# A change to a kernel

A Trainium2 kernel in raw Bass. Each change is traced through the code before it is run; then its result is given, and at the end why.

## The inputs

The reference program's inputs, by name, type and shape:

~~~text
x: float32 [32, 128, 128]
condB_deltat: float32 [32]
itok_B_0_6: int32 [32]
L0_cond_amplitudes: float32 [64]
L0_cond_frequencies: float32 [64]
L0_ffn_weight: float32 [128, 128]
L0_ffn_aux_weight1: float32 [128, 128]
L0_ffn_aux_weight2: float32 [128, 128]
L0_ffn_bias: float32 [128]
L1_cond_down_w: float32 [8, 128, 128]
L1_cond_down_b: float32 [8, 128]
L1_cond_up_w: float32 [8, 128, 128]
L1_cond_up_b: float32 [8, 128]
L1_cond_ln_g: float32 [8, 128]
L1_cond_ln_b: float32 [8, 128]
L1_ffn_Wr: float32 [8, 128]
L1_ffn_br: float32 [8]
L1_ffn_W1: float32 [8, 512, 128]
L1_ffn_b1: float32 [8, 512]
L1_ffn_W2: float32 [8, 128, 512]
L1_ffn_b2: float32 [8, 128]
~~~

## The kernel

This version passes the check below. Parts that the changes do not touch are left out, as marked.

~~~python
from contextlib import ExitStack
import concourse.bass as bass
from concourse import mybir
P = 128
BATCHES = 32
TOKENS = BATCHES * P
EXPERTS = 8
PROFILES = 8
FF = 512
CHUNKS = FF // P
GB = 4
GROUPS = BATCHES // GB
GN = GB * P
PART = 2 * GB
PITCH = TOKENS + P
# ... lines 16 to 21 stand in the diff
ID = 2 * P
NO_TOKEN = float(1 << 20)
CW = 260
# ... lines 25 to 35 left out
SP, PE, DVE = mybir.EngineType.SP, mybir.EngineType.PE, mybir.EngineType.DVE
ROUND = 1.5 * 2.0 ** 23
def adaln_moe(nc, xT, w0, bias0, waves, prof, cond, wr, br, w1, w2, b2, out):
    rows_d = nc.dram_tensor("expert_rows", (DUMMY + P, ROW), F32).ap()
    out_rows = out.rearrange("b s d -> (b s) d")
    with ExitStack() as ctx:
        def sb(name, shape, dt=F32):
            return ctx.enter_context(nc.sbuf_tensor(name, shape, dt))
        def sem(name):
            return ctx.enter_context(nc.semaphore(name))
# ... lines 46 to 57 left out
        ident = sb("ident", [P, P])
        swap = sb("swap", [P, P])
        before = sb("before", [P, P], BF16)
# ... lines 61 to 69 left out
        ang, turns, red, cosr, sin_t, cos_t, amp_t = (trig[:, i, :] for i in range(7))
        cs = sb("cs", [P, 2, BATCHES])
        rot_c = sb("rot_c", [P, 2, GB, P])
        rot = sb("rot", [P, 2, GB, P])
# ... lines 74 to 81 left out
        stats = sb("stats", [P, 2, GB, 6])
# ... lines 83 to 89 left out
        first = sb("first", [P, GB])
# ... lines 91 to 94 left out
        slot = sb("slot", [P, BATCHES], I32)
# ... lines 96 to 105 left out
        pastw = sb("pastw", [1, TILES, EXPERTS])
        tsum = sb("tsum", [1, TILES])
        esum = sb("esum", [1, TILES])
        pad_row = sb("pad_row", [1, EXPERTS], I32)
        tile_e = sb("tile_e", [1, TILES], I32)
        tile_r = sb("tile_r", [1, TILES], I32)
        rows = sb("rows", [P, 3, ROW])
        ids = sb("ids", [P, 6], I32)
        zero_i = sb("zero_i", [P, 1], I32)
        tileT = sb("tileT", [P, 3, P])
# ... lines 116 to 134 stand in the diff
        d_small = sem("d_small")
        d_x = [sem(f"d_x{g}") for g in range(GROUPS)]
        d_cond = [sem(f"d_cond{g}") for g in range(GROUPS)]
        d_experts = sem("d_experts")
        d_scatter = sem("d_scatter")
        d_late = sem("d_late")
# ... lines 141 to 147 stand in the diff
        s_wp = sem("s_wp")
        s_wpc = sem("s_wpc")
        s_chain = sem("s_chain")
        s_red = sem("s_red")
        s_amp = sem("s_amp")
        s_cs = sem("s_cs")
# ... lines 154 to 159 stand in the diff
        s_h = sem("s_h")
        s_tanh = sem("s_tanh")
        s_x1T = sem("s_x1T")
# ... lines 163 to 165 left out
        s_zc = sem("s_zc")
        s_y = sem("s_y")
        s_yc = sem("s_yc")
# ... lines 169 to 173 left out
        s_yhat = sem("s_yhat")
        s_nT = sem("s_nT")
        s_nTc = sem("s_nTc")
        s_nr = sem("s_nr")
        s_nrc = sem("s_nrc")
# ... lines 179 to 189 left out
        s_tiles = sem("s_tiles")
# ... lines 191 to 196 left out
        s_hloc = sem("s_hloc")
        s_hhic = sem("s_hhic")
        s_out = sem("s_out")
        s_res = sem("s_res")
        s_taken = sem("s_taken")
        s_resid = sem("s_resid")
        PICKS = 5
        N_CONST = 18
        N_ALL = N_CONST + 1
        block = ctx.enter_context(nc.Block(no_gpsimd_drain=True))
        def loaded(engine, table, first, high, n=3):
            at = slice(first, first + n) if isinstance(first, int) else bass.ds(first, n)
            return nc.values_load_multi_w_load_instructions(
                table[0:1, at], engines=(engine,), min_val=0, max_val=high,
# ... lines 211 to 221 stand in the diff
            sp.dma_start(prof_s[:, :], prof.rearrange("(a n) -> a n", a=1)).then_inc(d_prof, 16)
            sp.dma_start(x1T[:, 0, :], xT[:, 0:GN]).then_inc(d_x[0], 16)
            sp.dma_start(x1T[:, 1, :], xT[:, GN:2 * GN]).then_inc(d_x[1], 16)
            sp.wait_ge(d_prof, 16)
            for g in range(GROUPS):
                profiles = nc.values_load_multi_w_load_instructions(
                    prof_s[0:1, g * GB:(g + 1) * GB], engines=(SP,), min_val=0, max_val=PROFILES - 1)[1]
                for b, p in enumerate(profiles, g * GB):
# ... lines 230 to 233 left out
            sp.dma_start(w1_s[:, :, 0:EB], w1).then_inc(d_experts, 16)
            sp.dma_start(w1_s[:, :, EB:EW], b2.partition_broadcast(P)).then_inc(d_experts, 16)
            sp.dma_start(w2_s[:, :, :, :], w2).then_inc(d_experts, 16)
            def load_rows(k, r):
                sp.dma_start(rows[:, k, :], rows_d[bass.ds(r, P), :]).then_inc(d_rows[k], 16)
            sp.wait_ge(s_tiles, 1)
            starts = loaded(SP, tile_r, 0, DUMMY)
            sp.wait_ge(d_scatter, 16 * SOONER * GB)
            for t in range(3):
                load_rows(t, starts[t])
            def slot_free(tiles_done):
                sp.wait_ge(s_tT, tiles_done)
                sp.wait_ge(s_taken, tiles_done)
                sp.wait_ge(s_resid, tiles_done)
# ... lines 248 to 266 left out
            sp.wait_ge(s_tiles, 2)
            sp.wait_ge(d_late, 16 * (BATCHES - SOONER * GB))
# ... lines 269 to 272 left out
        def _(pool):
# ... lines 274 to 287 left out
            def amplitudes(part):
                at = slice(part * PART, (part + 1) * PART)
                pool.tensor_tensor(amp_t[:, at], amp_s.broadcast_to((P, PART)), delta_s[:, at], ALU.pow)\
                    .then_inc(s_amp, 1)
            def cos_part(g):
                pool.wait_ge(s_cs, 2 * (g * GB // PART + 1))
                if g >= 2:
                    pool.wait_ge(s_rot, GB * (g - 1))
                pool.tensor_tensor(rot_c[:, g % 2, :, :], ident[:, :].unsqueeze(1).broadcast_to((P, GB, P)),
                                   cs[:, 0, g * GB:(g + 1) * GB].unsqueeze(2).broadcast_to((P, GB, P)),
                                   ALU.mult).then_inc(s_rotc, 1)
# ... lines 299 to 302 left out
            def routing_constants():
                pool.affine_select(out=before[:, :], in_=before[:, :], compare_op=ALU.is_gt, fill=0.0, base=0,
                                   pattern=[[1, P]], channel_multiplier=-1).then_inc(s_const, 1)
                pool.memset(pad[:, ID:ID + 1].bitcast(I32), int(NO_TOKEN)).then_inc(s_const, 1)
                pool.iota(falling[:, :, :], pattern=[[0, GB], [-1, EXPERTS]], base=EXPERTS, channel_multiplier=0,
                          allow_small_or_imprecise_dtypes=True).then_inc(s_const, 1)
                pool.iota(area[:, :], pattern=[[PITCH, EXPERTS]], base=0, channel_multiplier=0,
                          allow_small_or_imprecise_dtypes=True).then_inc(s_const, 1)
                pool.iota(tau[:, :], pattern=[[1, TILES]], base=0, channel_multiplier=0,
                          allow_small_or_imprecise_dtypes=True).then_inc(s_const, 1)
                pool.iota(tau128[:, :], pattern=[[P, TILES]], base=0, channel_multiplier=0,
                          allow_small_or_imprecise_dtypes=True).then_inc(s_const, 1)
                pool.memset(payload[:, :, ID:ROW], 0.0).then_inc(s_const, 1)
                pool.memset(ones_8[:, :], 1.0).then_inc(s_const, 1)
                pool.memset(zero_i[:, :], 0).then_inc(s_const, 1)
                pool.wait_ge(s_const, N_CONST)
                pool.iota(payload[:, :, ID].bitcast(I32), pattern=[[P, BATCHES]], base=0, channel_multiplier=1)\
                    .then_inc(s_const, 1)
                pool.dma_start(rows_d[DUMMY:DUMMY + P, :], pad[:, :]).then_inc(d_dummy, 16)
            def add_x(g):
                pool.wait_ge(s_tanh, g + 1)
                pool.wait_ge(s_u, g + 1)
                pool.tensor_tensor(x1T[:, g, :], x1T[:, g, :], tanh_s[:, g % 2, :], ALU.add).then_inc(s_x1T, 1)
            def deviation(g):
                pool.wait_ge(s_var, g + 1)
                pool.tensor_tensor(rstd[:, g % 2, :], vareps[:, g % 2, :], neg_half[:, :], ALU.pow)\
                    .then_inc(s_rstd, 1)
            def scatter(g, batches=range(GB)):
                pool.wait_ge(s_slot, g + 1)
                pool.wait_ge(s_nrc, g + 1)
                pool.wait_ge(s_x1c, g + 1)
                pool.wait_ge(s_const, N_ALL)
                for b in (g * GB + i for i in batches):
                    pool.indirect_dma_start(
                        out=rows_d, out_offset=bass.IndirectOffsetOnAxis(ap=slot[:, b:b + 1], axis=0),
                        in_=payload[:, b, :], in_offset=None)\
                        .then_inc(d_scatter if g < SOONER else d_late, 16)
            last_token = pool.to_reg(TOKENS - 1)
            def take_ids(k, i, arrivals):
                pool.wait_ge(d_rows[k], arrivals)
                pool.tensor_tensor(ids[:, i:i + 1], rows[:, k, ID:ID + 1].bitcast(I32), zero_i[:, :], ALU.add)\
                    .then_inc(s_taken, 1)
            def store(k, i):
                pool.indirect_dma_start(
# ... lines 347 to 391 stand in the diff
            act.wait_ge(s_const, 6)
            nc.scalar.activation(warm[:, 0:1], neg_half[:, 0:1], ACT.Sin)
            act.dma_start(bias0_s[:, :], bias0.rearrange("(p a) -> p a", a=1)).then_inc(d_small, 16)
            act.dma_start(wr_s[:, :], wr).then_inc(d_small, 16)
            act.dma_start(br_s[:, :], br.partition_broadcast(P)).then_inc(d_small, 16)
            act.wait_ge(s_t1, 1)
            nc.scalar.activation(t1[:, :], ps_u[:, 0:P], ACT.Copy).then_inc(s_t1c, 1)
            act.wait_ge(s_wp, 1)
            nc.scalar.activation(wp[:, :], ps_h[:, 0:P], ACT.Copy).then_inc(s_wpc, 1)
            act.wait_ge(s_chain, 6)
# ... lines 402 to 407 stand in the diff
                    act.wait_ge(s_h, g - 1)
                nc.scalar.activation(u[:, g % 2, :], ps_u[:, :], ACT.Copy).then_inc(s_uc, 1)
            def tanh(g):
                act.wait_ge(s_h, g + 1)
                if g >= 2:
                    act.wait_ge(s_x1T, g - 1)
                nc.scalar.activation(tanh_s[:, g % 2, :], ps_h[:, :], ACT.Tanh, bias=bias0_s[:, 0:1])\
                    .then_inc(s_tanh, 1)
            def copy_x1(g):
                act.wait_ge(s_x1, g + 1)
                nc.scalar.activation(payload[:, g * GB:(g + 1) * GB, P:2 * P],
                                     ps_x1[:, :].rearrange("p (b d) -> p b d", b=GB), ACT.Copy).then_inc(s_x1c, 1)
            def relu_z(g):
                act.wait_ge(s_z, g + 1)
                if g >= 2:
                    act.wait_ge(s_y, g - 1)
                for b in range(g * GB, g * GB + GB):
                    op = nc.scalar.activation(zT[:, g % 2, cols(b)], ps_z[:, cols(b)], ACT.Relu,
                                              bias=cond_s[:, b, 2 * P:2 * P + 1])
                op.then_inc(s_zc, 1)
            def gain(g):
                act.wait_ge(s_nT, g + 1)
                if g >= 2:
                    act.wait_ge(s_log, g - 1)
                for b in range(g * GB, g * GB + GB):
                    op = nc.scalar.activation(xnT[:, g % 2, cols(b)], ps_n[:, cols(b)], ACT.Identity,
                                              scale=cond_s[:, b, 2 * P + 2:2 * P + 3],
                                              bias=cond_s[:, b, 2 * P + 3:2 * P + 4])
                op.then_inc(s_nTc, 1)
            def copy_xn(g):
                act.wait_ge(s_nr, g + 1)
                nc.scalar.activation(payload[:, g * GB:(g + 1) * GB, 0:P],
                                     ps_nr[:, :].rearrange("p (b d) -> p b d", b=GB), ACT.Copy).then_inc(s_nrc, 1)
            def copy_tile(k, tiles_done):
                act.wait_ge(s_tT, tiles_done)
                nc.scalar.activation(tileT[:, k, :], ps_t[:, k * P:(k + 1) * P], ACT.Copy).then_inc(s_tTc, 1)
            def relu_lo(k, tiles_done):
                act.wait_ge(s_hlo, tiles_done)
                for c in range(CHUNKS // 2):
                    op = nc.scalar.activation(hT[:, k, c * P:(c + 1) * P], ps_lo[:, c * P:(c + 1) * P],
# ... lines 448 to 465 stand in the diff
            relu_lo((TILES - 1) % 3, TILES)
        @block.tensor
        def _(pe):
            def keep_clock(bank_free, n):
                for _ in range(n):
                    nc.tensor.matmul(bank_free[:, 0:P], ones_b[:, :], ones_b[:, :], start=True, stop=True)
            pe.wait_ge(s_const, 6)
            keep_clock(ps_z, 24)
# ... lines 474 to 477 left out
            nc.tensor.matmul(ps_h[:, 0:P], w0_s[:, 0, :], t1[:, :], start=True, stop=True).then_inc(s_wp, 1)
            keep_clock(ps_z, 6)
            pe.wait_ge(s_wpc, 1)
            pe.wait_ge(s_const, 9)
            def mul_w(g):
# ... lines 483 to 491 left out
            def rotate(g):
                pe.wait_ge(s_uc, g + 1)
                pe.wait_ge(s_rot, GB * (g + 1))
                if g >= 1:
                    pe.wait_ge(s_tanh, g)
                for i in range(GB):
                    op = nc.tensor.matmul(ps_h[:, i * P:(i + 1) * P], u[:, g % 2, i * P:(i + 1) * P],
                                          rot[:, g % 2, i, :], start=True, stop=True)
                op.then_inc(s_h, 1)
            def turn_x1(g):
                pe.wait_ge(s_x1T, g + 1)
                if g >= 1:
                    pe.wait_ge(s_x1c, g)
                pe.wait_ge(s_uc, min(g + 2, GROUPS))
                for i in range(GB):
                    op = nc.tensor.transpose(ps_x1[:, i * P:(i + 1) * P], x1T[:, g, i * P:(i + 1) * P], ident[:, :])
                op.then_inc(s_x1, 1)
            def down(g):
                pe.wait_ge(d_cond[g], 16 * GB)
# ... lines 511 to 518 stand in the diff
                op.then_inc(s_z, 1)
            def up(g):
                pe.wait_ge(s_zc, g + 1)
                if g >= 1:
                    pe.wait_ge(s_yc, GB * g)
                for b in range(g * GB, g * GB + GB):
                    op = nc.tensor.matmul(ps_y[:, cols(b)], cond_s[:, b, P:2 * P], zT[:, g % 2, cols(b)],
                                          start=True, stop=True)
                op.then_inc(s_y, 1)
            def turn_y(g):
                pe.wait_ge(s_yc, GB * (g + 1))
                if g >= 2:
                    pe.wait_ge(s_yhat, g - 1)
                for i in range(GB):
                    op = nc.tensor.transpose(ps_yr[g % 2][:, i * P:(i + 1) * P], yT[:, g % 2, i * P:(i + 1) * P],
                                             ident[:, :])
                op.then_inc(s_yr, 1)
# ... lines 536 to 542 stand in the diff
                op.then_inc(s_nT, 1)
            def route(g):
                pe.wait_ge(s_nTc, g + 1)
                if g >= 1:
                    pe.wait_ge(s_slot, g)
                for i in range(GB):
# ... lines 549 to 557 stand in the diff
                op.then_inc(s_nr, 1)
            def prefix(g):
                pe.wait_ge(s_onehot, g + 1)
                pe.wait_ge(s_const, N_CONST)
# ... lines 562 to 574 left out
                if g in (SOONER - 1, GROUPS - 1):
                    pe.wait_ge(s_seen, g + 2)
                    op = nc.tensor.matmul(ps_cnt, ones_b[:, :], seen[:, (g + 1) % 2, :], start=True, stop=True,
                                          skip_group_check=True)
                op.then_inc(s_pre, 1)
# ... lines 580 to 585 stand in the diff
                for half, used, done in ((ps_lo, s_hloc, s_hlo), (ps_hi, s_hhic, s_hhi)):
                    if read is not None:
                        pe.wait_ge(used, read)
                    for c in range(CHUNKS // 2) if half is ps_lo else range(CHUNKS // 2, CHUNKS):
                        op = nc.tensor.matmul(half[:, c * P:(c + 1) * P], stage[:, k, c * P:(c + 1) * P],
                                              tileT[:, k, :], start=True, stop=True)
                    op.then_inc(done, 1)
            def output(k, e, tiles_ready, freed=None):
                pe.wait_ge(s_hloc, tiles_ready)
                pe.wait_ge(s_hhic, tiles_ready)
                if freed is not None:
                    pe.wait_ge(s_res, freed)
                for c in range(CHUNKS):
                    w2_e = w2_s[:, bass.ds(e, 1), c, :].rearrange("p a d -> p (a d)")
                    op = nc.tensor.matmul(ps_out[k][:, 0:P], hT[:, k, c * P:(c + 1) * P], w2_e,
# ... lines 601 to 637 stand in the diff
                        hidden((k + 1) % 3, j * 3 + (k + 2), j * 3 + (k + 1))
                        turn_tile((k + 2) % 3, j * 16 + (16 if k == 0 else 32))
# ... lines 640 to 646 stand in the diff
            hidden((TILES - 2) % 3, TILES - 1, TILES - 2)
            turn_tile((TILES - 1) % 3, 16 * (TILES // 3))
            output((TILES - 3) % 3, expert[0], TILES - 2, TILES - 5)
            hidden((TILES - 1) % 3, TILES, TILES - 1)
            output((TILES - 2) % 3, expert[1], TILES - 1, TILES - 4)
            output((TILES - 1) % 3, expert[2], TILES, TILES - 3)
        @block.vector
        def _(dve):
# ... lines 655 to 666 left out
            nc.vector.scalar_tensor_tensor(out=red, in0=turns, scalar=-TWO_PI_C, in1=ang,
                                           op0=ALU.mult, op1=ALU.add).then_inc(s_red, 1)
# ... lines 669 to 671 left out
            nc.vector.tensor_scalar(turns, red, -1.0, None, ALU.mult).then_inc(s_red, 1)
            dve.wait_ge(s_red, 3)
            nc.vector.tensor_tensor(ang, red, turns, ALU.max).then_inc(s_red, 1)
            dve.wait_ge(s_red, 4)
            nc.vector.tensor_scalar(cosr, ang, -1.0, 1.5707963267948966, ALU.mult, ALU.add).then_inc(s_chain, 1)
            dve.wait_ge(s_sin, 2)
            def tables(part):
                dve.wait_ge(s_amp, part + 1)
                for row, wave in enumerate((cos_t, sin_t)):
                    at = slice(part * PART, (part + 1) * PART)
                    nc.vector.tensor_tensor(cs[:, row, at], wave[:, at], amp_t[:, at], ALU.mult).then_inc(s_cs, 1)
            def build_rot(g, i):
# ... lines 684 to 691 stand in the diff
                b = g * GB + i
                nc.vector.scalar_tensor_tensor(out=rot[:, g % 2, i, :], in0=swap[:, :],
                                               scalar=cs[:, 1, b:b + 1], in1=rot_c[:, g % 2, i, :],
                                               op0=ALU.mult, op1=ALU.add).then_inc(s_rot, 1)
            def add_y(g, i):
# ... lines 697 to 702 left out
                nc.vector.scalar_tensor_tensor(out=yT[:, g % 2, cols(b)], in0=ps_y[:, cols(b)],
                                               scalar=cond_s[:, b, 2 * P + 1:2 * P + 2],
                                               in1=x1T[:, g, cols(b)], op0=ALU.add, op1=ALU.add).then_inc(s_yc, 1)
            def moments(g):
# ... lines 707 to 714 left out
            def add_eps(g):
                dve.wait_ge(s_mv, g + 1)
                nc.vector.tensor_scalar(vareps[:, g % 2, :], mv[:, g % 2, :, 1], EPS, None, ALU.add)\
                    .then_inc(s_var, 1)
            def normalise(g):
# ... lines 720 to 727 left out
                op.then_inc(s_yhat, 1)
            def wide(t):
                return t.unsqueeze(2).broadcast_to((P, GB, EXPERTS))
            def pick(g, part):
                if part == 0:
# ... lines 733 to 735 left out
                    nc.vector.tensor_tensor(logits[:, :, :], ps_log.rearrange("p (b e) -> p b e", b=GB),
                                            br_s[:, :].unsqueeze(1).broadcast_to((P, GB, EXPERTS)),
                                            ALU.add).then_inc(s_pick, 1)
# ... lines 739 to 754 left out
            def count(g, part):
# ... lines 756 to 763 left out
            def find_slot(g, part):
# ... lines 765 to 801 left out
            def sooner_tiles(part):
# ... lines 803 to 830 left out
                elif part == 6:
# ... lines 832 to 835 left out
                    nc.vector.tensor_tensor(tile_r[:, 0:SOON], tsum[:, 0:SOON], tau128[:, 0:SOON], ALU.add)\
                        .then_inc(s_tiles, 1)
            def later_tiles(part):
# ... lines 839 to 859 left out
                elif part == 8:
                    nc.vector.tensor_scalar(tile_r[:, SOON:TILES], tsum[:, 0:LATER], float(DUMMY), None, ALU.min)\
                        .then_inc(s_tiles, 1)
# ... lines 863 to 867 left out
            def stage_expert(k, e):
                nc.vector.tensor_scalar(stage[:, k, :], w1_s[:, bass.ds(e, 1), :].rearrange("p a f -> p (a f)"),
                                        1.0, None, ALU.mult).then_inc(s_stage, 1)
            def residual(k, arrivals, staged, freed=None):
                dve.wait_ge(d_rows[k], arrivals)
                dve.wait_ge(s_stage, staged)
                if freed is not None:
                    dve.wait_ge(s_res, freed)
                nc.vector.tensor_tensor(resid[:, k, :], rows[:, k, P:2 * P], stage[:, k, EB:EW], ALU.add)\
                    .then_inc(s_resid, 1)
            def relu_hi(k, tiles_done):
                dve.wait_ge(s_hhi, tiles_done)
                for c in range(CHUNKS // 2, CHUNKS):
# ... lines 881 to 931 stand in the diff
                between(0)
                if e is not None:
                    dve.wait_ge(s_hloc, t + 1)
                    dve.wait_ge(s_hhic, t + 1)
                    dve.wait_ge(s_resid, t + 1)
# ... lines 937 to 943 stand in the diff
            tables(0)
            dve.wait_ge(s_cs, 2)
            dve.wait_ge(s_const, 9)
            for i in range(GB):
                op = nc.vector.tensor_scalar(rot_c[:, 0, i, :], ident[:, :], cs[:, 0, i:i + 1], None, ALU.mult)
            op.then_inc(s_rotc0, 1)
            for i in range(GB):
# ... lines 951 to 998 stand in the diff
    from concourse import mybir as _mybir
    from concourse.bass_utils import run_bass_kernel_spmd as _run
    a = {k: np.asarray(v) for k, v in inputs.items()}
# ... lines 1002 to 1029 left out
~~~

## The check

Each version is built for the chip and then run in the instruction-level simulator with its race detector on. The run must end, and the outputs must be finite and agree with the reference within bounds. A version can fail by a data race, a semaphore race, a deadlock, NaN or inf, wrong values, a read of memory that it has not written, or a refusal by the build. The simulator fills memory that was never written with NaN and refuses most reads of bytes that still belong to an earlier tile. The race detector takes semaphore waits and drains, with what follows from them, as order. Queue order serves between TensorE's matmuls and transposes, except in the row-tile case below; on another engine it does not order a compute instruction's write after an earlier compute instruction's read, whatever the distance. It also counts as data races, when nothing orders them, two engines on one PSUM bank and 32-partition quadrant, reads included; two matmuls from different row tiles of one tiling mode into one bank and quadrant; and two Pool instructions in which different Q7 cores both read or both write the same 16 partitions, the cores being counted from each operand's start partition. A wait on an engine's compute instruction covers its earlier compute instructions. Most reads of SBUF or PSUM bytes last written under another tensor's name are refused, padding included.

## Change 1, to the kernel above

~~~diff
--- before.py
+++ after.py
@@ -16,6 +16,8 @@
 DUMMY = EXPERTS * PITCH
 TILES = TOKENS // P + EXPERTS - 1
 SOONER = 4
+OVERLAPPED = 5
+ACT_COS = 5
 SOON = SOONER * GB - EXPERTS + 1
 LATER = TILES - SOON
 ROW = 260
@@ -116,19 +118,19 @@
         stage = sb("stage", [P, 3, EW])
         hT = sb("hT", [P, 3, FF])
         resid = sb("resid", [P, 3, P])
-        res = sb("res", [P, 3, P])
+        res = sb("res", [P, 6, P])
         bank = [ctx.enter_context(nc.psum_tensor(f"bank{i}", [P, GN], F32)) for i in range(8)]
         ps_u, ps_h, ps_z, ps_y, ps_r = bank[0], bank[1], bank[2], bank[3], bank[7]
         ps_yr = (bank[4], bank[6])
         ps_n = bank[5]
-        ps_nr = ps_z
+        ps_nr = ps_n
         ps_x1 = ps_u
         ps_log = ps_r[:, 0:GB * EXPERTS]
         ps_pre = ps_r[:, 64:64 + GB * EXPERTS]
         ps_cnt = ps_r[:, 128:128 + EXPERTS]
-        ps_t = bank[3]
+        ps_t = bank[2]
         ps_lo, ps_hi = bank[0], bank[1]
-        ps_out = (bank[4], bank[6], bank[5])
+        ps_out = (bank[3], bank[4], bank[6])
         d_w0 = sem("d_w0")
         d_trig = sem("d_trig")
         d_prof = sem("d_prof")
@@ -141,7 +143,7 @@
         d_pads = sem("d_pads")
         d_dummy = sem("d_dummy")
         d_rows = [sem(f"d_rows{k}") for k in range(3)]
-        d_res = [sem(f"d_res{k}") for k in range(3)]
+        d_res = [sem(f"d_res{k}") for k in range(6)]
         s_const = sem("s_const")
         s_t1 = sem("s_t1")
         s_t1c = sem("s_t1c")
@@ -154,6 +156,7 @@
         s_sin = sem("s_sin")
         s_rotc0 = sem("s_rotc0")
         s_rotc = sem("s_rotc")
+        s_rotca = sem("s_rotca")
         s_rot = sem("s_rot")
         s_u = sem("s_u")
         s_uc = sem("s_uc")
@@ -211,11 +214,14 @@
                 skip_runtime_bounds_check_because="the table's values are in this range as they are made")[1]
         def cols(b):
             return slice(b % GB * P, b % GB * P + P)
-        def in_turn(lags):
-            for t in range(min(lags.values()), GROUPS + max(lags.values())):
-                for stage_name, lag in lags.items():
-                    if 0 <= t - lag < GROUPS:
-                        yield stage_name, t - lag
+        def in_turn(lags, tile_steps=()):
+            turns = [(g + lag, order, stage_name, g) for order, (stage_name, lag) in enumerate(lags.items())
+                     for g in range(GROUPS)]
+            turns += [(when, len(lags) + order, stage_name, t)
+                      for order, (stage_name, first, every, n) in enumerate(tile_steps)
+                      for t, when in ((t, first + every * t) for t in range(n))]
+            for _, _, stage_name, g in sorted(turns):
+                yield stage_name, g
         @block.sync
         def _(sp):
             sp.dma_start(waves_s[:, :], waves).then_inc(d_trig, 16)
@@ -347,45 +353,48 @@
                     out=out_rows, out_offset=bass.IndirectOffsetOnAxis(ap=ids[:, i:i + 1], axis=0),
                     in_=res[:, k, :], in_offset=None, bounds_check=last_token, oob_is_err=False)\
                     .then_inc(d_res[k], 16)
-            for stage_name, g in in_turn({"dev": 3, "cos": -2, "add": 0, "scatter": 5}):
-                if (stage_name, g) == ("scatter", GROUPS - 3):
-                    for t in range(3):
-                        take_ids(t, t, 16)
-                if stage_name == "cos" and g < 2 or stage_name == "scatter" and g > GROUPS - 3:
-                    continue
-                {"cos": cos_part, "add": add_x, "dev": deviation, "scatter": scatter}[stage_name](g)
-                if (stage_name, g) in (("add", 0), ("add", 1)):
-                    amplitudes(g + 2)
-                if (stage_name, g) == ("add", 2):
-                    routing_constants()
             def result_ready(t):
                 pool.wait_ge(s_res, t + 1)
                 pool.wait_ge(s_taken, t + 1)
-            take_ids(0, 3, 32)
-            scatter(GROUPS - 2, (0, 1))
-            result_ready(0)
-            store(0, 0)
-            scatter(GROUPS - 2, (2, 3))
-            take_ids(1, 4, 32)
-            result_ready(1)
-            store(1, 1)
-            take_ids(2, 5, 32)
-            scatter(GROUPS - 1)
-            result_ready(2)
-            store(2, 2)
-            with pool.Fori(0, (TILES - 6) // 6) as j:
+            def take_and_store(t):
+                result_ready(t)
+                if t >= 3:
+                    pool.wait_ge(d_res[(t - 3) % 6], 16 * ((t - 3) // 6 + 1))
+                take_ids((t + 3) % 3, (t + 3) % 6, 16 * ((t + 3) // 3 + 1))
+                store(t % 6, t % 6)
+            for stage_name, g in in_turn({"cos": -1.2, "add": 0.68, "dev": 1.82, "scatter0": 3.52, "scatter1": 3.96,
+                                          "scatter2": 4.13, "scatter3": 4.3},
+                                         (("take", 8.2, 0.01, 3), ("store", 9.15, 0.33, OVERLAPPED))):
+                if stage_name == "cos" and 2 <= g < ACT_COS:
+                    cos_part(g)
+                if stage_name == "add":
+                    add_x(g)
+                    if g < 2:
+                        amplitudes(g + 2)
+                    if g == 2:
+                        routing_constants()
+                if stage_name == "dev":
+                    deviation(g)
+                if stage_name.startswith("scatter"):
+                    scatter(g, (int(stage_name[-1]),))
+                if stage_name == "take":
+                    take_ids(g, g, 16)
+                if stage_name == "store":
+                    take_and_store(g)
+            for t in range(OVERLAPPED, 6):
+                take_and_store(t)
+            with pool.Fori(1, 6) as j:
                 for q in range(6):
-                    pool.wait_ge(s_res, j * 6 + (q + 4))
-                    pool.wait_ge(s_taken, j * 6 + (q + 6))
-                    take_ids(q % 3, q, j * 32 + 16 * (q // 3 + 3))
-                    store(q % 3, (q + 3) % 6)
-            for t in range(6 + (TILES - 6) // 6 * 6, TILES + 3):
-                result_ready(t - 3)
-                if t < TILES:
-                    take_ids(t % 3, t % 6, 16 * (t // 3 + 1))
-                store((t - 3) % 3, (t - 3) % 6)
-            for k in range(3):
-                pool.wait_ge(d_res[k], 16 * (TILES // 3))
+                    pool.wait_ge(s_res, j * 6 + (q + 1))
+                    pool.wait_ge(s_taken, j * 6 + (q + 1))
+                    pool.wait_ge(d_res[(q + 3) % 6], j * 16 + 16 * (q // 3))
+                    take_ids(q % 3, (q + 3) % 6, j * 32 + 16 * (q // 3 + 2))
+                    store(q, q)
+            for t in range(36, TILES):
+                result_ready(t)
+                store(t % 6, t % 6)
+            for k in range(6):
+                pool.wait_ge(d_res[k], 16 * ((TILES - 1 - k) // 6 + 1))
         @block.scalar
         def _(act):
             act.dma_start(w0_s[:, :, :], w0).then_inc(d_w0, 16)
@@ -402,6 +411,13 @@
             nc.scalar.activation(sin_t, red, ACT.Sin).then_inc(s_sin, 1)
             nc.scalar.activation(cos_t, cosr, ACT.Sin).then_inc(s_sin, 1)
             nc.scalar.activation(warm[:, 1:2], cosr[:, 0:1], ACT.Tanh)
+            def cos_part(g):
+                act.wait_ge(s_cs, 2 * (g * GB // PART + 1))
+                act.wait_ge(s_rot, GB * (g - 1))
+                for i in range(GB):
+                    op = nc.scalar.activation(rot_c[:, g % 2, i, :], ident[:, :], ACT.Copy,
+                                              scale=cs[:, 0, g * GB + i:g * GB + i + 1])
+                op.then_inc(s_rotca, 1)
             def copy_u(g):
                 act.wait_ge(s_u, g + 1)
                 if g >= 2:
@@ -448,18 +464,28 @@
                                               ACT.Relu, bias=stage[:, k, FF + c:FF + c + 1])
                 op.then_inc(s_hloc, 1)
             act.wait_ge(d_small, 48)
-            for stage_name, g in in_turn({"u": 0, "gain": 4, "z": 1, "tanh": 0, "x1": 1, "xn": 4}):
-                if (stage_name, g) == ("xn", GROUPS - 2):
-                    copy_tile(0, 1)
-                    relu_lo(0, 1)
-                    copy_tile(1, 2)
-                if (stage_name, g) == ("xn", GROUPS - 1):
-                    relu_lo(1, 2)
-                    copy_tile(2, 3)
+            for stage_name, g in in_turn({"cos": -1.2, "u": 0.13, "tanh": 0.39, "gain": 2.4, "x1": 1.36, "xn": 2.7, "z": 0.96},
+                                         (("copy", 8.2, 0.33, OVERLAPPED + 1), ("relu", 8.51, 0.33, OVERLAPPED))):
+                if stage_name == "cos" and g >= ACT_COS:
+                    cos_part(g)
+                if stage_name == "u":
+                    copy_u(g)
+                if stage_name == "tanh":
+                    tanh(g)
+                if stage_name == "gain":
+                    gain(g)
+                if stage_name == "x1":
+                    copy_x1(g)
+                if stage_name == "xn":
+                    copy_xn(g)
                 if stage_name == "z":
                     act.wait_ge(d_cond[g], 16 * GB)
-                {"u": copy_u, "tanh": tanh, "x1": copy_x1, "z": relu_z, "gain": gain, "xn": copy_xn}[stage_name](g)
-            with act.Fori(0, TILES // 3 - 1) as j:
+                    relu_z(g)
+                if stage_name == "copy":
+                    copy_tile(g % 3, g + 1)
+                if stage_name == "relu":
+                    relu_lo(g % 3, g + 1)
+            with act.Fori(1, TILES // 3 - 1) as j:
                 for k in range(3):
                     relu_lo((k + 2) % 3, j * 3 + (k + 3))
                     copy_tile(k, j * 3 + (k + 4))
@@ -511,8 +537,6 @@
                 pe.wait_ge(s_x1T, g + 1)
                 if g >= 1:
                     pe.wait_ge(s_zc, g)
-                if g >= 4:
-                    pe.wait_ge(s_nrc, g - 3)
                 for b in range(g * GB, g * GB + GB):
                     op = nc.tensor.matmul(ps_z[:, cols(b)], cond_s[:, b, 0:P], x1T[:, g, cols(b)],
                                           start=True, stop=True)
@@ -536,7 +560,7 @@
             def turn_yhat(g):
                 pe.wait_ge(s_yhat, g + 1)
                 if g >= 1:
-                    pe.wait_ge(s_nTc, g)
+                    pe.wait_ge(s_nrc, g)
                 for i in range(GB):
                     op = nc.tensor.transpose(ps_n[:, i * P:(i + 1) * P], yhat[:, g % 2, i * P:(i + 1) * P],
                                              ident[:, :])
@@ -549,9 +573,6 @@
                     op = nc.tensor.matmul(ps_log[:, i * EXPERTS:(i + 1) * EXPERTS],
                                           xnT[:, g % 2, i * P:(i + 1) * P], wr_s[:, :], start=True, stop=True)
                 op.then_inc(s_log, 1)
-                pe.wait_ge(s_zc, min(g + 4, GROUPS))
-                if g >= 1:
-                    pe.wait_ge(s_nrc, g)
                 for i in range(GB):
                     op = nc.tensor.transpose(ps_nr[:, i * P:(i + 1) * P], xnT[:, g % 2, i * P:(i + 1) * P],
                                              ident[:, :])
@@ -580,6 +601,10 @@
             def turn_tile(k, arrivals):
                 pe.wait_ge(d_rows[k], arrivals)
                 nc.tensor.transpose(ps_t[:, k * P:(k + 1) * P], rows[:, k, 0:P], ident[:, :]).then_inc(s_tT, 1)
+            def first_tile():
+                pe.wait_ge(s_tiles, 1)
+                pe.wait_ge(s_zc, GROUPS)
+                turn_tile(0, 16)
             def hidden(k, tiles_ready, read=None):
                 pe.wait_ge(s_stage, tiles_ready)
                 pe.wait_ge(s_tTc, tiles_ready)
@@ -601,37 +626,48 @@
                                           start=(c == 0), stop=(c == CHUNKS - 1))
                 op.then_inc(s_out, 1)
             pe.wait_ge(d_small, 48)
-            idle = {("prefix", GROUPS - 4): ps_h, ("route", GROUPS - 3): ps_h, ("nT", GROUPS - 3): ps_h,
-                    ("route", GROUPS - 2): ps_h, ("nT", GROUPS - 2): ps_h, ("prefix", GROUPS - 2): ps_out[1],
-                    ("route", GROUPS - 1): ps_out[1]}
-            steps = {"u": mul_w, "up": up, "h": rotate, "prefix": prefix, "yr": turn_y, "x1": turn_x1, "z": down,
-                     "nT": turn_yhat, "route": route}
-            for stage_name, g in in_turn({"up": 2, "u": 0, "nT": 4, "z": 1, "prefix": 5, "h": 0, "x1": 1, "yr": 2,
-                                          "route": 4}):
-                if (stage_name, g) in idle:
-                    keep_clock(idle[stage_name, g], 12)
-                if (stage_name, g) == ("prefix", GROUPS - 3):
-                    pe.wait_ge(s_tiles, 1)
+            def tile_step(t):
+                if t == 0:
+                    pe.wait_ge(d_experts, 48)
                     pe.wait_ge(s_x1c, GROUPS)
-                    turn_tile(0, 16)
-                if (stage_name, g) == ("route", GROUPS - 2):
-                    expert = loaded(PE, tile_e, 0, EXPERTS - 1)
-                    pe.wait_ge(d_experts, 48)
-                    hidden(0, 1)
-                    turn_tile(1, 16)
-                if (stage_name, g) == ("route", GROUPS - 1):
-                    hidden(1, 2, 1)
-                    turn_tile(2, 16)
-                    output(0, expert[0], 1)
-                if (stage_name, g) != ("prefix", GROUPS - 1):
-                    steps[stage_name](g)
-            hidden(2, 3, 2)
-            turn_tile(0, 32)
-            output(1, expert[1], 2)
-            prefix(GROUPS - 1)
-            hidden(0, 4, 3)
-            turn_tile(1, 32)
-            output(2, expert[2], 3)
+                hidden(t % 3, t + 1, t if t else None)
+                turn_tile((t + 1) % 3, 16 * ((t + 1) // 3 + 1))
+                if t % 3 == 1:
+                    experts[:] = loaded(PE, tile_e, t - 1, EXPERTS - 1)
+                if t == 1:
+                    pe.wait_ge(s_yc, GB * GROUPS)
+                if t == 3:
+                    pe.wait_ge(s_yhat, GROUPS)
+                if t:
+                    output((t - 1) % 3, experts[(t - 1) % 3], t, t - 3 if t > 3 else None)
+            experts = [None] * 3
+            for stage_name, g in in_turn({"up": 1.14, "u": 0, "nT": 2.28, "z": 0.9, "prefix": 3.1, "h": 0.26, "x1": 1.2,
+                                          "yr": 1.55, "route": 2.56},
+                                         (("turn", 8.16, 1, 1), ("tile", 8.45, 0.33, OVERLAPPED))):
+                if stage_name == "up":
+                    up(g)
+                if stage_name == "u":
+                    mul_w(g)
+                if stage_name == "nT":
+                    turn_yhat(g)
+                if stage_name == "z":
+                    down(g)
+                if stage_name == "prefix":
+                    prefix(g)
+                if stage_name == "h":
+                    rotate(g)
+                if stage_name == "x1":
+                    turn_x1(g)
+                if stage_name == "yr":
+                    turn_y(g)
+                if stage_name == "route":
+                    route(g)
+                if stage_name == "turn":
+                    first_tile()
+                if stage_name == "tile":
+                    tile_step(g)
+            for t in range(OVERLAPPED, 7):
+                tile_step(t)
             def tiles_between(first, last):
                 with pe.Fori(first, last) as j:
                     for k in range(3):
@@ -640,7 +676,7 @@
                         if k == 0:
                             expert = loaded(PE, tile_e, j * 3, EXPERTS - 1)
                         output(k, expert[k], j * 3 + (k + 1), j * 3 + (k - 2))
-            tiles_between(1, SOON // 3)
+            tiles_between(2, SOON // 3)
             pe.wait_ge(s_experts, 1)
             tiles_between(SOON // 3, TILES // 3 - 1)
             expert = loaded(PE, tile_e, TILES - 3, EXPERTS - 1)
@@ -684,8 +720,10 @@
                 if i == 0:
                     if g == 0:
                         dve.wait_ge(s_rotc0, 1)
+                    elif g < ACT_COS:
+                        dve.wait_ge(s_rotc, g)
                     else:
-                        dve.wait_ge(s_rotc, g)
+                        dve.wait_ge(s_rotca, g - ACT_COS + 1)
                     dve.wait_ge(s_cs, 2 * (g * GB // PART + 1))
                     if g >= 2:
                         dve.wait_ge(s_h, g - 1)
@@ -881,51 +919,12 @@
                     op = nc.vector.tensor_scalar(hT[:, k, c * P:(c + 1) * P], ps_hi[:, c * P:(c + 1) * P],
                                                  stage[:, k, FF + c:FF + c + 1], 0.0, ALU.add, ALU.max)
                 op.then_inc(s_hhic, 1)
-            def front_step(t, between=lambda part: None):
-                routed, added, built, normed = t - 5, t - 2, t + 1, t - 3
-                routing, adding = 0 <= routed < GROUPS, 0 <= added < GROUPS
-                building, norming = 0 <= built < GROUPS, 0 <= normed < GROUPS
-                if norming:
-                    moments(normed)
-                if routing:
-                    if routed == 0:
-                        dve.wait_ge(s_const, N_CONST)
-                        dve.wait_ge(d_small, 48)
-                    pick(routed, 0)
-                if norming:
-                    add_eps(normed)
-                for part in range(1, 6):
-                    if routing:
-                        pick(routed, part)
-                    between(part - 1)
-                    if adding and part < 5:
-                        add_y(added, part - 1)
-                if t in (1, 2):
-                    tables(t + 1)
-                if building:
-                    build_rot(built, 0)
-                if routing:
-                    count(routed, 0)
-                between(5)
-                if building:
-                    build_rot(built, 1)
-                if routing:
-                    count(routed, 1)
-                between(6)
-                if building:
-                    build_rot(built, 2)
-                    build_rot(built, 3)
-                if routing and routed < GROUPS - 2:
-                    for part in range(3):
-                        find_slot(routed, part)
-                if norming:
-                    normalise(normed)
             def result(k, tiles_done, stored=None):
                 dve.wait_ge(s_out, tiles_done)
                 dve.wait_ge(s_resid, tiles_done)
                 if stored is not None:
                     dve.wait_ge(d_res[k], stored)
-                nc.vector.tensor_tensor(res[:, k, :], ps_out[k][:, 0:P], resid[:, k, :], ALU.add)\
+                nc.vector.tensor_tensor(res[:, k, :], ps_out[k % 3][:, 0:P], resid[:, k % 3, :], ALU.add)\
                     .then_inc(s_res, 1)
             def step(t, e, between=lambda i: None):
                 relu_hi(t % 3, t + 1)
@@ -937,7 +936,7 @@
                     stage_expert(t % 3, e)
                 between(1)
                 if t >= 1:
-                    result((t - 1) % 3, t, 16 * ((t - 1) // 3) if t > 3 else None)
+                    result((t - 1) % 6, t, 16 * ((t - 1) // 6) if t > 6 else None)
                 between(2)
                 if t + 1 < TILES:
                     residual((t + 1) % 3, 16 * ((t + 1) // 3 + 1), t + 2, t - 1 if t >= 2 else None)
@@ -951,48 +950,72 @@
                 build_rot(0, i)
             nc.vector.memset(seen[:, 0, :], 0.0).then_inc(s_seen, 1)
             tables(1)
-            for t in range(SOONER + 5):
-                front_step(t)
-            front_step(SOONER + 5, sooner_tiles)
-            dve.wait_ge(s_tiles, 1)
-            dve.wait_ge(d_experts, 48)
-            expert = loaded(DVE, tile_e, 0, EXPERTS - 1)
-            front_step(SOONER + 6, lambda part: stage_expert(part, expert[part]) if part < 3 else None)
-            expert = loaded(DVE, tile_e, 3, EXPERTS - 1)
-            residual(0, 16, 1)
-            step(0, expert[0])
-            front_step(GROUPS + 3)
-            for part in range(3):
-                find_slot(GROUPS - 2, part)
-            step(1, expert[1])
-            front_step(GROUPS + 4)
-            step(2, expert[2])
-            for part in range(3):
-                find_slot(GROUPS - 1, part)
+            expert = [None] * 6
+            lags = {"norm": 2.09, "add0": 1.28, "slot0": 3.3, "add1": 1.34, "slot1": 3.36, "add2": 1.4, "slot2": 3.42,
+                    "add3": 1.46, "stats": 1.56, "eps": 1.73, "pick0": 2.73, "rot0": -0.25, "pick1": 2.78,
+                    "rot1": -0.2, "pick2": 2.83, "rot2": -0.15, "pick3": 2.88, "rot3": -0.1, "pick4": 2.93,
+                    "pick5": 2.98, "count0": 3.03, "count1": 3.06}
+            for stage_name, g in in_turn(lags, (("soon", 6.52, 0.085, 7), ("stage", 7.7, 0.12, 3), ("resid", 8.47, 1, 1),
+                                                ("step", 8.66, 0.33, OVERLAPPED))):
+                if stage_name == "norm":
+                    normalise(g)
+                if stage_name.startswith("add"):
+                    add_y(g, int(stage_name[-1]))
+                if stage_name.startswith("slot"):
+                    find_slot(g, int(stage_name[-1]))
+                if stage_name == "stats":
+                    moments(g)
+                if stage_name == "eps":
+                    add_eps(g)
+                if stage_name == "pick0" and g == 0:
+                    dve.wait_ge(s_const, N_CONST)
+                    dve.wait_ge(d_small, 48)
+                if stage_name.startswith("pick"):
+                    pick(g, int(stage_name[-1]))
+                if stage_name == "rot0" and g in (2, 3):
+                    tables(g)
+                if stage_name.startswith("rot") and g:
+                    build_rot(g, int(stage_name[-1]))
+                if stage_name.startswith("count"):
+                    count(g, int(stage_name[-1]))
+                if stage_name == "soon":
+                    sooner_tiles(g)
+                if stage_name == "stage":
+                    if g == 0:
+                        dve.wait_ge(s_tiles, 1)
+                        dve.wait_ge(d_experts, 48)
+                        expert[:] = loaded(DVE, tile_e, 0, EXPERTS - 1, 6)
+                    stage_expert(g, expert[g])
+                if stage_name == "resid":
+                    residual(0, 16, 1)
+                if stage_name == "step":
+                    if g == 3:
+                        expert[:] = loaded(DVE, tile_e, 6, EXPERTS - 1) * 2
+                    step(g, expert[(g + 3) % 6])
             nc.vector.tensor_tensor(pad_row[:, :], ps_cnt[0:1, :], area[0:1, :], ALU.add).then_inc(s_padrow, 1)
-            for part in range(4):
+            for part in range(5):
                 later_tiles(part)
-            expert = loaded(DVE, tile_e, 6, EXPERTS - 1)
-            step(3, expert[0], lambda i: later_tiles(4 + i))
-            step(4, expert[1], lambda i: later_tiles(7 + i) if i < 2 else None)
-            step(5, expert[2], lambda i: later_tiles(9 + i) if i < 2 else None)
+            step(5, expert[2], lambda i: later_tiles(5 + i))
+            for part in range(8, 11):
+                later_tiles(part)
             dve.wait_ge(s_experts, 1)
             step(6, loaded(DVE, tile_e, 9, EXPERTS - 1)[0])
-            with dve.Fori(2, TILES // 3 - 2) as j:
-                for k in range(3):
-                    relu_hi((k + 1) % 3, j * 3 + (k + 2))
-                    if k == 0:
-                        expert = loaded(DVE, tile_e, j * 3 + 4, EXPERTS - 1)
-                    dve.wait_ge(s_hloc, j * 3 + (k + 2))
-                    dve.wait_ge(s_hhic, j * 3 + (k + 2))
-                    dve.wait_ge(s_resid, j * 3 + (k + 2))
-                    stage_expert((k + 1) % 3, expert[k])
-                    result(k, j * 3 + (k + 1), j * 16)
-                    residual((k + 2) % 3, j * 16 + (16 if k == 0 else 32), j * 3 + (k + 3), j * 3 + k)
-            last = loaded(DVE, tile_e, TILES - 3, EXPERTS - 1)[1:]
-            for t in range(TILES - 5, TILES):
-                step(t, last[t - TILES + 5] if t < TILES - 3 else None)
-            result((TILES - 1) % 3, TILES, 16 * ((TILES - 1) // 3))
+            with dve.Fori(1, 5) as j:
+                for k in range(6):
+                    relu_hi((k + 1) % 3, j * 6 + (k + 2))
+                    if k % 3 == 0:
+                        expert = loaded(DVE, tile_e, j * 6 + (k + 4), EXPERTS - 1)
+                    dve.wait_ge(s_hloc, j * 6 + (k + 2))
+                    dve.wait_ge(s_hhic, j * 6 + (k + 2))
+                    dve.wait_ge(s_resid, j * 6 + (k + 2))
+                    stage_expert((k + 1) % 3, expert[k % 3])
+                    result(k, j * 6 + (k + 1), j * 16)
+                    residual((k + 2) % 3, j * 32 + 16 * ((k + 2) // 3 + 1), j * 6 + (k + 3), j * 6 + k)
+            for t in range(31, TILES):
+                if t in (31, 34):
+                    last = loaded(DVE, tile_e, t + 3, EXPERTS - 1, min(3, TILES - t - 3))
+                step(t, last[(t - 31) % 3] if t < TILES - 3 else None)
+            result((TILES - 1) % 6, TILES, 16 * ((TILES - 1) // 6))
 def kernel(**inputs):
     import numpy as np
     import concourse.bacc as _bacc
~~~

### Trace

1. Hunks in order.
 - Constants OVERLAPPED = 5, ACT_COS = 5.
 - `res` grows from 3 to 6 slots. `ps_nr` moves to bank 5, `ps_t` to bank 2, `ps_out` to banks 3, 4, 6.
 - `d_res` becomes six semaphores; `s_rotca` is new.
 - `in_turn` sorts by fractional times.
 - Pool: finer scatters, `take_and_store`, loop Fori(1, 6).
 - ACT: its own `cos_part` for g >= 5, new order, Fori(1, 12).
 - PE: waits dropped in `down` and `route`, the one in `turn_yhat` changed, `first_tile` and `tile_step` added.
 - DVE: `front_step` replaced by a time table; six result slots.

2. Bank 5, with `ps_n` and `ps_nr` together. `gain(g)` reads it after s_nT. `route(g)` waits `s_nTc, g + 1` before its transposes. `turn_yhat(g+1)` waits `s_nrc, g + 1`, so `copy_xn(g)` has finished. PE order is nT(g) at g+2.28, route(g) at g+2.56, nT(g+1) at g+3.28. The removed s_nrc wait is replaced.

3. xnT reuse: `gain(g)` waits `s_log, g - 1`, which precedes route(g-2)'s transposes. It also waits `s_nT, g + 1`, whose matmuls follow those transposes on PE, and PE completes in order.

4. Bank 2: `first_tile` waits `s_zc, GROUPS`, the last reader of ps_z. Each later turn_tile(t+1) follows hidden(t), which waits `s_tTc, t + 1`, so no ACT copy overlaps a transpose.

5. Banks 0 and 1: tile_step(0) waits `s_x1c, GROUPS`. ACT ran tanh(7) at 7.39 before copy_x1(7) at 8.36, so ps_h is free as well.

6. Banks 3, 4, 6: output(0) follows `s_yc, GB * GROUPS`. output(1) at t=2 (9.11) follows turn_yhat(6) at 8.28, which waited s_yhat >= 7 and covers the last bank 4 reader. output(2) follows `s_yhat, GROUPS`. Tile 3 returns to bank 3 with freed = 1.

7. cos_part: Pool makes g = 2, 3, 4. build_rot(4) waits s_rotc 4, and build_rot(5) waits s_rotca 1. The maker of g = 1 is left out, but its count was already relied on. ACT cos_part(5) waits s_rot >= 16, so build_rot(3) has read slot 1. The same wait carries DVE's `s_const, 9`, which covers `ident`. `scale` is a [P, 1] fp32 operand, legal on ScalarE.

8. Pool tiles. t=0 takes tile 3 at 32. t=4 takes tile 7 at 48. t=5 takes tile 8. In the loop with j=1, q=0: tile 6, take tile 9 at 32+32 = 64, d_res[3] >= 16. With j=3, q=4: tile 22, take tile 25 into column 1, d_res[1] >= 64, which is four stores (1, 7, 13, 19). j=5, q=5 takes tile 38. Stores 36 to 38 follow. The final waits are 7, 7, 7, 6, 6, 6 stores, 39 in all.

9. DVE tiles. `expert[(g + 3) % 6]` gives 3, 4, 5; then the doubled list gives 6, 7, and step 5 stages 8. Step 6 stages 9. Loop j=1, k=0: relu tile 7, stage tile 10, result tile 6 with d_res[0] >= 16, residual tile 8 at 32+16 = 48. j=4, k=5: relu tile 30. Steps 31 to 38 load 34..36 and then 37, 38; t=35 picks 38. Indices agree.

10. PE and ACT tiles. tile_step loads experts at t=1 and 4; t=6 uses index 2 for tile 5. tiles_between(2, 3) starts with hidden tile 7. ACT copies 0..5 and relus 0..4; Fori(1, 12) begins with relu 5, copy 6 and ends with relu 37, copy 38.

11. Is there a cycle? Pool's store(4) at 10.47 waits s_res 5 before scatter(7). s_res 5 comes from DVE step(5), which needs tile 6 only, one of the nine sooner tiles. tile_step(5) needs hloc 5 (relu at 9.83) and d_rows[0] 48, whose load needs s_taken 4, from store(0). SP's middle lines are left out. No cycle in printed lines.

12. Bank 7 holds ps_log, ps_pre and ps_cnt. Does anything read it after s_slot? prefix(3), at 6.10, writes ps_cnt. find_slot(3) ends at 6.42 and raises s_slot to 4. DVE then runs add3(5) at 6.46 and sooner_tiles(0) at 6.52, (1) at 6.605, (2) at 6.69, all before pick0(4) at 6.73. PE route(4), at 6.56, writes ps_log in the same bank over all partitions.

13. Which waits hold route(4)? `s_nTc, 5` leads back to normalise(4) at 6.09, and `s_slot, 4` to 6.42. The preceding turn_y(5) at 6.55 waits s_yc 24, from add_y(5, 3) at 6.46. All precede sooner_tiles(0) on DVE. Nothing printed orders route(4) after that part, or the part after route(4).

14. In the earlier version `pick(4, 0)` came before sooner_tiles(0). It needed route(4)'s logits, and prefix(4) still waited for the one-hot; a ps_cnt read there was fenced on both sides. The body of sooner_tiles is left out. ps_cnt is made at g = SOONER - 1 for the sooner table, and the printed `pad_row` read uses the g = 7 copy, so a read in the opening part is the likely reading, not a shown one. The Trainium skill's PSUM page makes a TensorE write and a VectorE read on one bank and quadrant a collision even at different columns.

15. The pad_row read comes after find_slot(7); no PE work in bank 7 follows prefix(7), so the second table is safe.

16. Weighing: counts, slots and the other banks close. The open place is the ps_cnt read at 6.52 against route(4), possible only if an early sooner part reads PSUM, which is probable. It would be reported as a bank conflict on bank 7, quadrant 0. No other fault competes, so a data race is the forecast, with real doubt because of the unseen body.

Verdict before the run: it fails with a data race (chance of passing: 49 in 100).

### Result

The version passed the check. It also gave the right result on a Trainium2 chip.

## Why change 1 passed

A near version deadlocked:

~~~text
DeadlockException: Deadlock detected!
simulate(): machine quiescent with 27 timeline(s) still parked — deadlock:
  core 0 I-1342: parked on SemWait { wait: SyncWait { sync_type: semaphore, id: 185, ant_name: Some("s_hlo"), wait_mode: sem_ge_imm, wait_value: Some(1), wait_reg: None }, receive_overhead_ns: 8 }
  core 0 I-1935: parked on SemWait { wait: SyncWait { sync_type: semaphore, id: 154, ant_name: Some("s_x1c"), wait_mode: sem_ge_imm, wait_value: Some(8), wait_reg: None }, receive_overhead_ns: 12 }
[cut]
~~~

From that version to this one:

~~~diff
--- before.py
+++ after.py
@@ -358,6 +358,8 @@
                 pool.wait_ge(s_taken, t + 1)
             def take_and_store(t):
+                result_ready(t)
+                if t >= 3:
+                    pool.wait_ge(d_res[(t - 3) % 6], 16 * ((t - 3) // 6 + 1))
                 take_ids((t + 3) % 3, (t + 3) % 6, 16 * ((t + 3) // 3 + 1))
-                result_ready(t)
                 store(t % 6, t % 6)
             for stage_name, g in in_turn({"cos": -1.2, "add": 0.68, "dev": 1.82, "scatter0": 3.52, "scatter1": 3.96,
@@ -386,4 +388,5 @@
                     pool.wait_ge(s_res, j * 6 + (q + 1))
                     pool.wait_ge(s_taken, j * 6 + (q + 1))
+                    pool.wait_ge(d_res[(q + 3) % 6], j * 16 + 16 * (q // 3))
                     take_ids(q % 3, (q + 3) % 6, j * 32 + 16 * (q // 3 + 2))
                     store(q, q)
@@ -462,5 +465,5 @@
                 op.then_inc(s_hloc, 1)
             act.wait_ge(d_small, 48)
-            for stage_name, g in in_turn({"cos": -1.2, "u": 0.13, "tanh": 0.39, "gain": 2.4, "x1": 1.6, "xn": 2.7, "z": 0.96},
+            for stage_name, g in in_turn({"cos": -1.2, "u": 0.13, "tanh": 0.39, "gain": 2.4, "x1": 1.36, "xn": 2.7, "z": 0.96},
                                          (("copy", 8.2, 0.33, OVERLAPPED + 1), ("relu", 8.51, 0.33, OVERLAPPED))):
                 if stage_name == "cos" and g >= ACT_COS:
@@ -639,5 +642,5 @@
                     output((t - 1) % 3, experts[(t - 1) % 3], t, t - 3 if t > 3 else None)
             experts = [None] * 3
-            for stage_name, g in in_turn({"up": 1.14, "u": 0, "nT": 2.28, "z": 0.9, "prefix": 3.1, "h": 0.26, "x1": 1.5,
+            for stage_name, g in in_turn({"up": 1.14, "u": 0, "nT": 2.28, "z": 0.9, "prefix": 3.1, "h": 0.26, "x1": 1.2,
                                           "yr": 1.55, "route": 2.56},
                                          (("turn", 8.16, 1, 1), ("tile", 8.45, 0.33, OVERLAPPED))):
~~~

The delicate place is bank 0, which serves `ps_x1` and then `ps_lo`. `tile_step(0)` waits `pe.wait_ge(s_x1c, GROUPS)` before `hidden` overwrites it, and s_x1c reaches 8 only after PE's `turn_x1(7)` and ACT's `copy_x1(7)`. The sorted times must put `turn_x1(7)` ahead of `tile_step(0)` on PE and `copy_x1(7)` ahead of `relu_lo(0, 1)` on ACT. With `"x1": 1.2`, `turn_x1(7)` sits at 8.2, before the tile at 8.45. With `"x1": 1.36`, `copy_x1(7)` sits at 8.36, before `relu_lo(0, 1)` at 8.51.

In the near version, `"x1": 1.5` put `turn_x1(7)` at 8.5, behind the PE wait: likely I-1935 on s_x1c 8. `"x1": 1.6` put the copy at 8.6, behind the ACT wait: likely I-1342 on s_hlo 1. Each queue's later step held what an earlier wait needed. Moving only one would still deadlock (not run): PE would block on its own later transpose, or PE and ACT on each other. The rule, that a queue cannot pass its own wait, comes from the code and agrees with the message.

The Pool hunks guard a different reuse. The added `d_res` waits finish the scatter that reads an `ids` column before `take_ids` rewrites it. The message does not test them.

The trace in hindsight. Steps 14 and 16 went wrong. Step 14 called a `ps_cnt` read in an early `sooner_tiles` part "the likely reading, not a shown one", and step 16 made it the forecast. The times in step 12 and the missing printed fence in step 13 were right, but the conflict was inferred. The race-detected run found no such conflict, and the printed lines never established the access.

Step 11 looked for a cycle only through Pool's `store(4)`. It never placed `pe.wait_ge(s_x1c, GROUPS)` against `turn_x1(7)`: 8.45 against 8.2. Step 5 had 8.36 for the copy, yet used it only for `ps_h` and did not set it against the relu at 8.51. Those four times, which follow from the printed lags, show the ordering that the near version broke and why it holds here.

Step 8's counts are right (39 stores, `d_res[1] >= 64`), but it did not say what the wait protects: column 1 of `ids`, last read by the store of tile 19.

To carry over. When a change interleaves two phases by sorted times on several in-order queues, place each new cross-phase wait against the last producer step on its own queue and on every queue in the chain. An access in unseen code should lower confidence, not become the finding.
